# A change to a kernel

A Trainium2 kernel in raw Bass. Each change is traced through the code before it is run; then its result is given, and at the end why.

## The inputs

From the reference program:

~~~python
kernel_name = 'mk_prb_d1_jaxref_r4_58ec1c'
~~~

The reference program's inputs, by name, type and shape:

~~~text
L0_attn_inputs_q: float32 [16, 512, 256]
L0_attn_Wq: float32 [256, 256]
L0_attn_bq: float32 [256]
L0_attn_Wk: float32 [256, 256]
L0_attn_bk: float32 [256]
L0_attn_Wv: float32 [256, 256]
L0_attn_bv: float32 [256]
L0_attn_Wo: float32 [256, 256]
L0_attn_bo: float32 [256]
L0_ffn_w_in: float32 [1024, 256]
L0_ffn_w_out: float32 [256, 512]
L0_ffn_w1: float32 [1024, 256]
L0_ffn_w2: float32 [8, 256, 512]
L0_ffn_wg: float32 [2, 256]
L0_ffn_we: float32 [8, 256]
L0_ffn_gb: float32 [2]
L0_ffn_eb: float32 [8]
~~~

## The kernel

This version passes the check below. Parts that the changes do not touch are left out, as marked.

~~~python
import numpy as np
import concourse.bass as bass
from concourse import mybir
from contextlib import ExitStack
def layer_program(nc, x, w_k, w_v, w_q, w_o, w_in, w_out, w_exp, w_rt, b_q, b_kl, b_o,
                  c_stay, c_round, out):
    f32, f32r, bf16, i32 = mybir.dt.float32, mybir.dt.float32r, mybir.dt.bfloat16, mybir.dt.int32
    ALU = mybir.AluOpType
    ACT = mybir.ActivationFunctionType
    AX = mybir.AxisListType.X
    P = 128
    HP = 32
    QG = P // HP
    B, S, D = 16, 512, 256
    N = B * S
    TB = S // P
    DC = D // P
    HC = 4
# ... lines 19 to 21 left out
    NSLOT = 32
    TILES = (N + NCLS * (P - 1)) // P
    NH = (TILES + TB - 1) // TB
    NT = NH * TB
    GT = 2 * TB
    NG = (TILES + GT - 1) // GT
    LAST_TILES = TILES - (NG - 1) * GT
    CAP = N + P
    SENT = NCLS * CAP
    ROWS = SENT + P
    H1 = 512
    W1 = 2 * 1024
# ... lines 34 to 40 stand in the diff
    ctx = ExitStack()
    with ctx:
        def sb(name, shape, dt):
            return ctx.enter_context(nc.sbuf_tensor(name, shape, dt))
        def sem(name):
            return ctx.enter_context(nc.semaphore(name))
        def pair(name, shape):
            return sb(name + "_hi", shape, f32r), sb(name + "_lo", shape, f32r)
        KL = D + 10
# ... lines 50 to 52 left out
        wout_hi, wout_lo = pair("wout", [P, HC, D])
        wexp_hi, wexp_lo = pair("wexp", [P, W1 + B * UNIT])
        wo = sb("wo", [P, DC, D], f32)
        wstage = sb("wstage", [P, 1024], f32)
        xt = sb("xt", [P, TB, D], f32)
        res = sb("res", [P, TB, D], f32)
        xn = xt
# ... lines 60 to 65 left out
        qn = kb[:, :, :].rearrange("p t n -> p (t n)").rearrange("p (c s) -> p c s", c=DC)
        phiq = sb("phiq", [P, DC, S], f32)
# ... lines 68 to 73 left out
        ident = stay[:, 0:P]
# ... lines 75 to 81 left out
        round_f = relut[:, 0, 0:3 * P]
# ... lines 83 to 86 left out
        bq = sb("bq", [P, DC], f32)
        nbq = sb("nbq", [P, DC], f32)
        bkl = sb("bkl", [P, KL], f32)
        bk, brt = bkl[:, 0:D], bkl[:, D:KL]
        bo_t = sb("bo_t", [P, D], f32)
        bo = bo_t[:, :]
        stats = sb("stats", [P, TB, 6], f32)
        mv = sb("mv", [P, TB, 2], f32)
# ... lines 95 to 100 stand in the diff
        kvT = sb("kvT", [P, DC, P], f32)
        rn = relut[:, 0, DC * P:(DC + 1) * P]
# ... lines 103 to 126 left out
        info = sb("info", [P, 4], f32)
        info_i = sb("info_i", [1, 3 * NT], i32)
        experts_i = info_i[:, 0:2 * NT].rearrange("p (t n) -> p t n", n=2)
        at_i = info_i[:, 2 * NT:3 * NT]
# ... lines 131 to 142 left out
        rh_hi = [xnT_hi[:, n, :].rearrange("p (j k) -> p j k", j=HC) for n in range(2)] + [h_hi[:, n, :].rearrange("p (j k) -> p j k", j=HC) for n in range(2)]
        rh_lo = [xnT_lo[:, n, :].rearrange("p (j k) -> p j k", j=HC) for n in range(2)] + [h_lo[:, n, :].rearrange("p (j k) -> p j k", j=HC) for n in range(2)]
        ring = [res[:, t, :] for t in range(TB)] + [relut[:, t // 2, (t % 2) * D:(t % 2 + 1) * D] for t in range(TB)]
# ... lines 146 to 150 left out
        sums = relut[:, 1, 352:352 + 4 * NSLOT].rearrange("p (n c) -> p n c", n=2)
# ... lines 152 to 156 left out
        bank = [ctx.enter_context(nc.psum_tensor(f"bank{i}", [P, 512], f32)) for i in range(8)]
        kv_w_ld = sem("kv_w_ld")
# ... lines 159 to 168 stand in the diff
        fill_st = sem("fill_st")
        w_round = sem("w_round")
        w_split = sem("w_split")
        ffn_split = sem("ffn_split")
        w1_split = sem("w1_split")
        fill_set = sem("fill_set")
        const_set = sem("const_set")
        pool_set = sem("pool_set")
# ... lines 177 to 188 left out
        nb_done = sem("nb_done")
# ... lines 190 to 198 left out
        sil_rdy = sem("sil_rdy")
        rsil_rdy = sem("rsil_rdy")
        hhi_rdy = sem("hhi_rdy")
# ... lines 202 to 207 stand in the diff
        xT_rdy = sem("xT_rdy")
        tlo = sem("tlo")
# ... lines 210 to 214 left out
        gate_rdy = sem("gate_rdy")
        rg_rdy = sem("rg_rdy")
        kvm_rdy = sem("kvm_rdy")
        var_rdy = sem("var_rdy")
        rank_rd = sem("rank_rd")
        row_rdy = sem("row_rdy")
        rn_rdy = sem("rn_rdy")
        qn_rdy = sem("qn_rdy")
        qlo_rdy = sem("qlo_rdy")
        mlo_rdy = sem("mlo_rdy")
# ... lines 225 to 227 left out
        t_link = sem("t_link")
        ystep = sem("ystep")
        infoi_rdy = sem("infoi_rdy")
# ... lines 231 to 233 left out
        rstd_rdy = sem("rstd_rdy")
# ... lines 235 to 241 left out
        out_st = [sem(f"out_st{t}") for t in range(GT)]
        idxc_rdy = sem("idxc_rdy")
        cur_rdy = sem("cur_rdy")
        tr_done = sem("tr_done")
# ... lines 246 to 251 stand in the diff
            if not isinstance(n, int) or n > 0:
                e.wait_ge(s, n)
        def wait_apart(e, s, n):
            wait(e, s, n)
            if not isinstance(n, int):
                e.sem_inc(passed, 1)
# ... lines 258 to 260 left out
        def first_row(b):
            return isinstance(b, int) and b == 0
# ... lines 263 to 267 left out
        def flat(buf):
            return buf[:, :, :].rearrange("p t n -> p (t n)")
        def by_chunk(cols, n):
            return cols.rearrange("p (c n) -> p c n", n=n)
        stage_kv = [
# ... lines 273 to 276 left out
        stage_q = [(by_chunk(expt[:, 0, :], D), w_q, wq_hi[:, :, :], wq_lo[:, :, :])]
        stage_in = [
            (flat(res), w_in[:, 0, :], win_hi[:, 0, :], win_lo[:, 0, :]),
            (flat(phiq), w_in[:, 1, :], win_hi[:, 1, :], win_lo[:, 1, :]),
        ]
        w1_parts = [wstage[:, :], flat(gated)]
# ... lines 283 to 288 stand in the diff
            return x[bass.ds(b, 1), :, :].rearrange("o (t p) d -> p (o t) d", p=P)
        def mm3(e, to, w_hi, w_lo, m_hi_, m_lo_, first_, last_, free=False):
            e.matmul(to, w_hi, m_hi_, start=first_, stop=False, skip_group_check=free)
            e.matmul(to, w_hi, m_lo_, start=False, stop=False, skip_group_check=free)
            return e.matmul(to, w_lo, m_hi_, start=False, stop=last_, skip_group_check=free)
        def pieces(e, at, t, first):
            for i in range(first, first + 2):
                e.dma_start(hb[t][32 * i:32 * i + 32, :].rearrange("p (b f) -> p b f", b=TB),
# ... lines 297 to 344 stand in the diff
            for n in range(NCLS + 1):
                if n < NCLS:
                    g, k = divmod(n, NCLS // 2)
                    j, i = PAIRS[k]
                    end = sp.value_load(ends[0:1, 16 * g + 4 * j + i:16 * g + 4 * j + i + 1], min_val=0, max_val=SENT)
                    tail = bass.ds(end, P)
# ... lines 351 to 353 left out
            sp.wait_ge(wexp_split, B)
# ... lines 355 to 377 left out
        def _(pe):
# ... lines 379 to 392 left out
            def hidden(j, banks):
                for half in range(2):
                    lo = half * 512 + j * P
                    for c in range(DC):
                        mm = mm3(pe, bank[banks[half]][:, :], win_hi[:, c, lo:lo + P], win_lo[:, c, lo:lo + P],
                                 xnT_hi[:, c, :], xnT_lo[:, c, :], c == 0, c == DC - 1)
                mm.then_inc(hid_done, 1)
            def routed(t, banks):
                for half in range(2):
                    for c in range(DC):
                        mm = mm3(pe, bank[banks[half]][:, :], xnT_hi[:, c, t * P:(t + 1) * P], xnT_lo[:, c, t * P:(t + 1) * P],
                                 w1_hi[:, c, half * H1:(half + 1) * H1], w1_lo[:, c, half * H1:(half + 1) * H1], c == 0, c == DC - 1)
                mm.then_inc(rh_done, 1)
            def batch(b, last):
                for t in range(TB):
                    if t == 0:
                        wait(pe, rg_rdy, TB * b)
                    x_hi, x_lo = xnT_hi[:, :, t * P:(t + 1) * P], xnT_lo[:, :, t * P:(t + 1) * P]
                    for c in range(DC):
                        if t == 0:
                            pe.wait_ge(tlo, DC * b + c + 1)
# ... lines 414 to 419 stand in the diff
                        mm = mm3(pe, bank[7 if t < 2 else 0][:, (t % 2) * D:(t % 2 + 1) * D], x_hi[:, c, :], x_lo[:, c, :],
                                 wkv_hi[:, c, KL:KL + D], wkv_lo[:, c, KL:KL + D], t % 2 == 0 and c == 0, c == DC - 1, True)
# ... lines 422 to 428 stand in the diff
                    for c in range(DC):
                        mm = mm3(pe, bank[4 + o][:, :], wq_hi[:, c, o * P:(o + 1) * P], wq_lo[:, c, o * P:(o + 1) * P],
                                 xnT_hi[:, c, :], xnT_lo[:, c, :], c == 0, c == DC - 1)
                    mm.then_inc(q_done, 1)
                if first_row(b):
                    pe.wait_ge(ffn_split, 1)
                    pe.wait_ge(const_set, 1)
                wait(pe, base_rdy, DC * b)
# ... lines 437 to 440 left out
                for c in range(DC):
                    for t in range(TB):
                        for n in range(QG):
                            at = c * P + n * HP
                            mm = pe.matmul(bank[2][n * HP:(n + 1) * HP, c * (HP + 1):(c + 1) * (HP + 1)], phik[:, t, at:at + HP],
# ... lines 446 to 455 left out
                W = NSLOT
                pe.matmul(bank[5][:, 256:256 + TB * W], triones[:, 0, :], oh[:, :, :].rearrange("p t c -> p (t c)"),
                          start=True, stop=False, skip_group_check=True)
                for n in range(TB, 0, -1):
                    o = 256 + (TB + 1 - n) * W
                    mm = pe.matmul(bank[5][:, o:o + n * W], triones[:, 1, :], oh[:, 0:n, :].rearrange("p t c -> p (t c)"),
                                   start=False, stop=(n == 1), skip_group_check=True)
# ... lines 463 to 478 stand in the diff
                pe.wait_ge(rg_rdy, TB * b + 1)
# ... lines 480 to 510 stand in the diff
                        for j in js:
                            mm3(pe, y(t), h_hi[:, j, t * P:(t + 1) * P], h_lo[:, j, t * P:(t + 1) * P],
                                wout_hi[:, j, :], wout_lo[:, j, :], t % 2 == 0 and j == 0, False, True)
                pe.wait_ge(mlo_rdy, b + 1)
                pe.wait_ge(qlo_rdy, DC * (b + 1))
                pe.wait_ge(hlo_rdy, HC * (b + 1))
                for t in range(TB):
# ... lines 518 to 520 left out
                    mm = mm3(pe, y(t), h_hi[:, 3, t * P:(t + 1) * P], h_lo[:, 3, t * P:(t + 1) * P],
# ... lines 522 to 529 left out
            pe.wait_ge(infoi_rdy, 1)
            pe.wait_ge(rsil_rdy, TB * B)
            pe.wait_ge(rg_rdy, TB * B)
            expert_regs = [nc.alloc_registers(f"expert{n}", [mybir.EngineType.PE]) for n in range(2 * GT)]
            def experts_in(q, half):
                nc.regs_load(expert_regs[2 * TB * half:2 * TB * (half + 1)],
                             experts_i[:, bass.ds(q * TB, TB), :].rearrange("p t n -> p (t n)"))
            def group(g, last):
                tiles = LAST_TILES if last else GT
# ... lines 539 to 556 stand in the diff
        @block.scalar
        def _(act):
            def high_parts(stage):
                for buf, _, hi, _ in stage:
                    act.copy(hi, buf).then_inc(w_round, 1)
            def first_high():
                for c in range(DC):
                    act.wait_ge(t_done, c + 1)
                    act.copy(xnT_hi[:, c, :], bank[2 + 2 * c][:, :]).then_inc(thi, 1)
            def t_high(b):
                act.wait_ge(xT_rdy, 2 * b)
                act.wait_ge(hid_done, HC * b)
# ... lines 569 to 574 stand in the diff
                act.activation(gated[:, j % 2, :], bank[gate_bank][:, :], ACT.Silu).then_inc(sil_rdy, 1)
            def high(b, j):
                act.wait_ge(gate_rdy, HC * b + j + 1)
                act.copy(h_hi[:, j, :], gated[:, j % 2, :]).then_inc(hhi_rdy, 1)
            def routed_silu(b, t, gate_bank):
                act.wait_ge(rh_done, TB * b + t + 1)
# ... lines 581 to 587 stand in the diff
                    wait(act, acc_done, b)
                    act.copy(v[:, 2 * i:2 * i + 2, :, :, 0:HP].rearrange("p t c h n -> p (t c h) n"),
                             bank[7 if i == 0 else 0][:, :].rearrange("p (o n) -> p o n", n=HP)).then_inc(v_rdy, 1)
                    act.wait_ge(kb_rdy, TB * b + 2 * i + 2)
                    wait(act, hs_st, 16 * TB * b)
                    src = kb[:, 2 * i:2 * i + 2, :].rearrange("p t n -> p (t n)")
# ... lines 594 to 604 stand in the diff
                    act.activation(expt[:, o, :], bank[4 + o][:, :], ACT.Relu, bias=nbq[:, o:o + 1], scale=-1.0).then_inc(neg_rdy, 1)
                    act.activation(relut[:, o, :], bank[4 + o][:, :], ACT.Relu, bias=bq[:, o:o + 1])
                    act.wait_ge(neg_rdy, 4 * b + o + 3)
                    act.activation(expt[:, o, :], expt[:, o, :], ACT.Exp, scale=-1.0).then_inc(eq_rdy, 1)
                wait(act, y_done, DC * b)
# ... lines 610 to 615 stand in the diff
                act.wait_ge(acc_done, b + 1)
                act.wait_ge(phiq_rdy, DC * (b + 1))
# ... lines 618 to 626 stand in the diff
                silu(b, 2, 0)
                high(b, 2)
                silu(b, 3, 3)
# ... lines 630 to 641 stand in the diff
            rounds(act, batch, B)
            def high_tile(t, g):
                act.wait_ge(tr_done, GT * g + t + 1)
                wait(act, sw_done, GT * g + t - 3)
                act.copy(rh_hi[t % TB], hT[t % 2]).then_inc(thi2, 1)
            def group(g, last):
                tiles = LAST_TILES if last else GT
# ... lines 649 to 664 left out
            act.wait_ge(hid_done, HC * B)
            act.wait_ge(rh_done, TB * B)
            high_tile(0, 0)
            act.wait_ge(qlo_rdy, DC * B)
            for t in range(2, TB):
                pieces(act, rows_at[t], t, 2)
            rounds(act, group, NG)
# ... lines 672 to 677 stand in the diff
                state[:] = n, 0
            def link(ins):
# ... lines 680 to 686 stand in the diff
                    if first_row(b):
                        dve.wait_ge(x0_ld[t], 16)
                    ins = dve.bn_stats(stats[:, t, :], xt[:, t, :])
# ... lines 690 to 699 stand in the diff
                    dve.tensor_scalar(phik[:, t, :].rearrange("p (c i k) -> p c i k", c=DC, k=32),
                                      xt[:, t, :].rearrange("p (i c k) -> p c i k", c=DC, k=32),
                                      mv[:, t, 0:1], rstd[:, t:t + 1], ALU.subtract, ALU.mult).then_inc(xn_rdy, 1)
            def normalise(b):
                dve.wait_ge(rstd_rdy, b + 1)
                for t in range(TB):
                    ins = dve.tensor_scalar(xn[:, t, :], xt[:, t, :], mv[:, t, 0:1], rstd[:, t:t + 1], ALU.subtract, ALU.mult)
                ins.then_inc(xn_rdy, 1)
# ... lines 708 to 788 left out
            def routed_gate(b, t, up_bank):
                dve.wait_ge(rsil_rdy, TB * b + t + 1)
                dve.tensor_tensor(hs[t], hs[t], bank[up_bank][:, :], ALU.mult).then_inc(rg_rdy, 1)
            def batch(b, last):
# ... lines 793 to 797 left out
                def phi_k(i):
                    dve.wait_ge(ek_rdy, 2 * b + i + 1)
                    wait(dve, acc_done, b)
                    wait(dve, hs_st, 16 * TB * b)
                    dve.scalar_tensor_tensor(phik[:, 2 * i:2 * i + 2, :].rearrange("p t n -> p (t n)"),
                                             kb[:, 2 * i:2 * i + 2, :].rearrange("p t n -> p (t n)"), 0.0,
                                             expt[:, i, :], ALU.max, ALU.add).then_inc(phik_rdy, 1)
                if not first_row(b):
                    if not last:
                        norm(b + 1)
# ... lines 808 to 813 stand in the diff
                logits_in(b)
                phi_k(1)
                probabilities(b)
                wait(dve, rt_done, b)
                best_two(b)
                if first_row(b):
                    dve.wait_ge(ffn_split, HC)
# ... lines 821 to 834 left out
                for c in range(DC):
                    ins = dve.scalar_tensor_tensor(kvm[:, c, :], bv[:, c, :], ksum[:, c:c + 1], acc[:, c, 0:HP],
# ... lines 837 to 843 left out
                if last:
                    dve.wait_ge(wexp_split, B)
                    dve.wait_ge(rank_rd, B)
# ... lines 847 to 849 left out
                wait(dve, m_done, b)
                for i in range(4):
# ... lines 852 to 859 stand in the diff
                dve.wait_ge(kstep, KS * b + 4)
# ... lines 861 to 864 left out
                dve.scalar_tensor_tensor(rn, rhigh, low_row, rn, ALU.mult, ALU.add).then_inc(kstep, 1)
# ... lines 866 to 892 stand in the diff
                    x_transposed(b + 1, 1)
                    t_low(b + 1)
                if last:
                    for t in range(2):
                        transposed(t, 0)
# ... lines 898 to 910 stand in the diff
                step(dve.tensor_copy(sums[:, 0, NSLOT:], cnt_i[:, :]))
                a, k = 0, 1
                while k < NSLOT:
# ... lines 914 to 920 stand in the diff
                dve.tensor_tensor(memt[:, 1, :], memb[:, :], slot_eb, ALU.mult)
                step(dve.scalar_tensor_tensor(memt[:, 2, :], first, -float(P), slot_rel, ALU.mult, ALU.add))
                step(dve.scalar_tensor_tensor(memt[:, 2, :], memt[:, 2, :], part128, memb[:, :], ALU.add, ALU.mult))
                step(dve.tensor_reduce(info[:, 0:3], memt, AX, ALU.add))
                dve.tensor_scalar(info[:, 2:3], info[:, 2:3], float(SENT), None, ALU.add).then_inc(info_rdy, 1)
            def low_parts(stage, n):
                for buf, _, hi, lo in stage:
                    n += 1
                    dve.wait_ge(w_round, n)
                    ins = dve.tensor_tensor(lo, buf, hi.bitcast(f32), ALU.subtract)
                ins.then_inc(w_split, 1)
            def transposed(t, g):
                dve.wait_ge(h_ld[t % TB], 64 * (2 * g + t // TB + 1))
                wait(dve, tlo2, GT * g + t - 1)
                dve.transpose(hT[t % 2].rearrange("p j (b k) -> p b j k", b=TB),
                              hb[t % TB].rearrange("p (b j k) -> p b j k", b=TB, j=HC)).then_inc(tr_done, 1)
            def low(t, g):
                dve.wait_ge(thi2, GT * g + t + 1)
                dve.tensor_tensor(rh_lo[t % TB], hT[t % 2], rh_hi[t % TB].bitcast(f32), ALU.subtract).then_inc(tlo2, 1)
            dve.memset(triones[:, 1, :], 1.0).then_inc(warm_set, 1)
            dve.memset(v[:, :, :, :, HP:HP + 1].rearrange("p t c h n -> p (t c h) n"), 1.0)
            dve.memset(kvT[:, :, :], 0.0)
# ... lines 943 to 952 stand in the diff
            dve.tensor_copy(triones[:, 0, :], tri_f)
            dve.tensor_copy(spread[:, :, :], spread_f)
# ... lines 955 to 968 stand in the diff
                    if t < GT:
                        step(t, g)
                    else:
                        step(t - GT, g + 1)
            def group(g, last):
                tiles = LAST_TILES if last else GT
# ... lines 975 to 985 stand in the diff
            low(2, 0)
            dve.wait_ge(base_st, 16 * B)
            dve.wait_ge(m_done, B)
            rounds(dve, group, NG)
        @block.gpsimd
        def _(pool):
            pool.memset(fill[:, :, 1:4], 0).then_inc(fill_set, 1)
            pool.memset(fill[:, :, 0:1], N).then_inc(fill_set, 1)
            pool.memset(mhalf[:, :], -0.5).then_inc(pool_set, 1)
            pool.memset(rows[:, :, 3:4], 0).then_inc(pool_set, 1)
            pool.wait_ge(pool_set, 2)
            def reciprocal_root(b):
                pool.wait_ge(var_rdy, b + 1)
                pool.tensor_tensor(rstd[:, :], var[:, :], mhalf[:, :], ALU.pow).then_inc(rstd_rdy, 1)
# ... lines 1000 to 1016 left out
            def batch(b, last):
                def scatter(d, src, t, done):
                    pool.indirect_dma_start(d, bass.IndirectOffsetOnAxis(ap=pos_i[:, t:t + 1], axis=0), src, None).then_inc(done, 16)
                def biased():
                    pool.wait_ge(r_ld, 16 * (b + 1))
                    for t in range(TB):
                        ins = pool.tensor_tensor(res[:, t, :], res[:, t, :], bo, ALU.add)
                    ins.then_inc(res_rdy, 1)
                if not first_row(b):
                    if not last:
                        reciprocal_root(b + 1)
                    biased()
                    split(b, b * UNIT + W1, UNIT)
                if last:
                    pool.wait_ge(wexp_split, B)
                    pool.memset(zeros, 0.0).then_inc(zero_set, 1)
# ... lines 1033 to 1055 stand in the diff
                return [of[:, k * 256:(k + 1) * 256] for k in range(n)]
            def low_part(buf, hi, lo, done):
# ... lines 1058 to 1078 stand in the diff
                for t in range(TB):
                    wait_apart(pool, out_st[TB * half + t], 16 * g)
                pool.tensor_copy(cur[:, half, :, :], tab[:, bass.ds((2 * g + half) * TB, TB), :]).then_inc(cur_rdy, 1)
                wait_apart(pool, cur_rdy, 2 * g + half + 1)
                pool.tensor_copy(idx_cur[:, half, :], cur[:, half, :, 0]).then_inc(idxc_rdy, 1)
            def scatter(g, t):
                if t % TB == 0:
                    wait_apart(pool, idxc_rdy, 2 * g + t // TB + 1)
                wait_apart(pool, ysum, GT * g + t + 1)
# ... lines 1088 to 1101 left out
def constants(bv):
    P, D, N = 128, 256, 8192
    p = np.arange(P)
    ident = np.eye(P, dtype=np.float32)
# ... lines 1106 to 1161 left out
~~~

## The check

Each version is built for the chip and then run in the instruction-level simulator with its race detector on. The run must end, and the outputs must be finite and agree with the reference within bounds. A version can fail by a data race, a semaphore race, a deadlock, NaN or inf, wrong values, a read of memory that it has not written, or a refusal by the build. The simulator fills memory that was never written with NaN and refuses most reads of bytes that still belong to an earlier tile. The race detector takes semaphore waits and drains, with what follows from them, as order. Queue order serves between TensorE's matmuls and transposes, except in the row-tile case below; on another engine it does not order a compute instruction's write after an earlier compute instruction's read, whatever the distance. It also counts as data races, when nothing orders them, two engines on one PSUM bank and 32-partition quadrant, reads included; two matmuls from different row tiles of one tiling mode into one bank and quadrant; and two Pool instructions in which different Q7 cores both read or both write the same 16 partitions, the cores being counted from each operand's start partition. A wait on an engine's compute instruction covers its earlier compute instructions. Most reads of SBUF or PSUM bytes last written under another tensor's name are refused, padding included.

## Change 1, to the kernel above

~~~diff
--- before.py
+++ after.py
@@ -34,7 +34,7 @@
     UNIT = E * HC * D // B
     KS = 7
     EPS_LN, EPS_N = 1e-5, 1e-6
-    WARM = 56
+    WARM = 64
     h_d = nc.dram_tensor("h_d", (ROWS, H1), f32, kind="Internal").ap()
     tab_d = nc.dram_tensor("tab_d", (ROWS, 4), i32, kind="Internal").ap()
     xn_d = nc.dram_tensor("xn_d", (S, D), f32, kind="Internal").ap()
@@ -95,6 +95,7 @@
         var = sb("var", [P, TB], f32)
         mhalf = sb("mhalf", [P, TB], f32)
         rstd = sb("rstd", [P, TB], f32)
+        nmean = sb("nmean", [P, TB], f32)
         ksum = sb("ksum", [P, DC], f32)
         khead = sb("khead", [P, DC, 32], f32)
         kvm = relut[:, 0, 0:DC * HP].rearrange("p (c n) -> p c n", c=DC)
@@ -159,10 +160,11 @@
         q_w_ld = sem("q_w_ld")
         in_w_ld = sem("in_w_ld")
         out_w_ld = sem("out_w_ld")
-        w1_ld = sem("w1_ld")
+        w1_ld = [sem(f"w1_ld{n}") for n in range(2)]
         x_ld = sem("x_ld")
         x0_ld = [sem(f"x0_ld{t}") for t in range(TB)]
         stay_ld = sem("stay_ld")
+        c_ld = sem("c_ld")
         warm_set = sem("warm_set")
         r_ld = sem("r_ld")
         w_ld = sem("w_ld")
@@ -202,6 +204,7 @@
         qhi_rdy = sem("qhi_rdy")
         mhi_rdy = sem("mhi_rdy")
         kvT_rdy = sem("kvT_rdy")
+        centred = sem("centred")
         xn_rdy = sem("xn_rdy")
         xn_st = sem("xn_st")
         xn_ld = sem("xn_ld")
@@ -246,6 +249,7 @@
         thi2 = sem("thi2")
         tlo2 = sem("tlo2")
         sw_done = sem("sw_done")
+        half_done = sem("half_done")
         ysum = sem("ysum")
         block = ctx.enter_context(nc.Block())
         def wait(e, s, n):
@@ -283,6 +287,8 @@
         stage_w1 = [(w1_parts[n], w_exp[:, n * 1024:(n + 1) * 1024], wexp_hi[:, n * 1024:(n + 1) * 1024],
                      wexp_lo[:, n * 1024:(n + 1) * 1024]) for n in range(2)]
         stage_out = [(by_chunk(wstage[:, :], D), w_out, wout_hi[:, :, :], wout_lo[:, :, :])]
+        wout_hi_, wout_lo_ = flat(wout_hi), flat(wout_lo)
+        stage_flat_out = [(wstage[:, :], w_out, wout_hi_, wout_lo_)]
         def out_rows(b):
             return out[bass.ds(b * S, S), :].rearrange("(t p) d -> p t d", p=P)
         def x_rows(b):
@@ -297,48 +303,55 @@
                             h_d[bass.ds(at, P), i * P:(i + 1) * P].rearrange("(b p) f -> p b f", b=TB)).then_inc(h_ld[t], 16)
         @block.sync
         def _(sp):
-            for t in range(TB):
+            for t in (0, 2):
                 sp.dma_start(xt[:, t, :], x[0, t * P:(t + 1) * P, :]).then_inc(x0_ld[t], 16)
             def loads(done, pairs, stage):
                 for to, of in [(buf, of) for buf, of, _, _ in stage] + pairs:
                     sp.dma_start(to, of).then_inc(done, 16)
             sp.dma_start(stay[:, :], c_stay).then_inc(stay_ld, 16)
-            loads(q_w_ld, [(bkl[:, :], b_kl), (bq[:, :], b_q), (round_f, c_round)], stage_q)
+            loads(q_w_ld, [], stage_q)
+            loads(c_ld, [(bkl[:, :], b_kl), (bq[:, :], b_q)], [])
             loads(in_w_ld, [], stage_in)
-            loads(w1_ld, [], stage_w1)
+            loads(c_ld, [(round_f, c_round)], [])
+            sp.wait_ge(xn_rdy, TB)
+            sp.dma_start(xt[:, :, :], x_rows(1)).then_inc(x_ld, 16)
+            for n in range(2):
+                loads(w1_ld[n], [], stage_w1[n:n + 1])
             loads(out_w_ld, [(bo, b_o), (wo[:, :, :], w_o)], [])
             sp.wait_ge(fill_set, 2)
             for c in range(NCLS):
                 sp.dma_start(tab_d[c * CAP:(c + 1) * CAP, :].rearrange("(p n) w -> p n w", p=P), fill[:, :, :]).then_inc(fill_st, 16)
             sp.dma_start(tab_d[SENT:ROWS, :], fill[:, 0, :]).then_inc(fill_st, 16)
+            def next_rows(b):
+                wait_apart(sp, xn_rdy, TB + b + 1)
+                sp.dma_start(xn_d.rearrange("(t p) d -> p t d", p=P), xn[:, :, :]).then_inc(xn_st, 16)
+                wait_apart(sp, xn_st, 16 * (b + 1))
+                for i in range(4):
+                    sp.dma_start(xt[32 * i:32 * i + 32, :, :].rearrange("p t d -> p (t d)").rearrange("p (b f) -> p b f", f=D // 4),
+                                 xn_d[:, i * (D // 4):(i + 1) * (D // 4)].rearrange("(b p) f -> p b f", p=32)).then_inc(xn_ld, 16)
             def load(b, last):
-                if not last:
-                    if first_row(b):
-                        sp.wait_ge(xn_rdy, TB)
-                    else:
+                def unit():
+                    sp.dma_start(wstage[:, 0:UNIT], w_exp[:, bass.ds(b * UNIT + W1, UNIT)]).then_inc(w_ld, 16)
+                if first_row(b):
+                    sp.wait_ge(w1_split, 1)
+                    loads(out_w_ld, [], stage_out)
+                    sp.wait_ge(ffn_split, HC)
+                    sp.dma_start(res[:, :, :], x_rows(0)).then_inc(r_ld, 16)
+                    next_rows(0)
+                    sp.wait_ge(ffn_split, HC + 1)
+                    unit()
+                else:
+                    if not last:
                         wait_apart(sp, xT_rdy, 2 * b)
-                    sp.dma_start(xt[:, :, :], x_rows(b + 1)).then_inc(x_ld, 16)
-                if first_row(b):
-                    sp.wait_ge(ffn_split, HC)
-                else:
+                        sp.dma_start(xt[:, :, :], x_rows(b + 1)).then_inc(x_ld, 16)
                     wait_apart(sp, base_rdy, DC * b)
                     sp.dma_start(out_rows(b - 1), res[:, :, :]).then_inc(base_st, 16)
                     wait_apart(sp, base_st, 16 * b)
-                sp.dma_start(res[:, :, :], x_rows(b)).then_inc(r_ld, 16)
-                if first_row(b):
-                    sp.wait_ge(w1_split, 1)
-                    loads(out_w_ld, [], stage_out)
-                    sp.wait_ge(ffn_split, HC + 1)
-                else:
+                    sp.dma_start(res[:, :, :], x_rows(b)).then_inc(r_ld, 16)
                     sp.wait_ge(wexp_split, b)
-                sp.dma_start(wstage[:, 0:UNIT], w_exp[:, bass.ds(b * UNIT + W1, UNIT)]).then_inc(w_ld, 16)
-                if not last:
-                    wait_apart(sp, xn_rdy, TB + b + 1)
-                    sp.dma_start(xn_d.rearrange("(t p) d -> p t d", p=P), xn[:, :, :]).then_inc(xn_st, 16)
-                    wait_apart(sp, xn_st, 16 * (b + 1))
-                    for i in range(4):
-                        sp.dma_start(xt[32 * i:32 * i + 32, :, :].rearrange("p t d -> p (t d)").rearrange("p (b f) -> p b f", f=D // 4),
-                                     xn_d[:, i * (D // 4):(i + 1) * (D // 4)].rearrange("(b p) f -> p b f", p=32)).then_inc(xn_ld, 16)
+                    unit()
+                    if not last:
+                        next_rows(b)
             rounds(sp, load, B)
             sp.wait_ge(zero_set, 1)
             sp.wait_ge(ends_rdy, 1)
@@ -414,6 +427,8 @@
                         mm = mm3(pe, bank[t][:, 0:KL], x_hi[:, c, :], x_lo[:, c, :],
                                  wkv_hi[:, c, 0:KL], wkv_lo[:, c, 0:KL], c == 0, c == DC - 1)
                     mm.then_inc(k_done, 1)
+                    if first_row(b) and t == 0:
+                        pe.wait_ge(w_split, 2)
                     if t == 2:
                         pe.wait_ge(kb_rdy, TB * b + 1)
                     for c in range(DC):
@@ -422,7 +437,7 @@
                     if t % 2 == 1:
                         mm.then_inc(v_done, 1)
                 if first_row(b):
-                    pe.wait_ge(w_split, 2)
+                    pe.wait_ge(w_split, 3)
                 for o in range(DC):
                     if o == 1:
                         wait(pe, base_rdy, DC * b - 1)
@@ -463,16 +478,19 @@
                 mm.then_inc(rt_done, 1)
                 pe.wait_ge(phiq_rdy, DC * (b + 1))
                 pe.wait_ge(kstep, KS * b + 2)
-                pe.wait_ge(gate_rdy, HC * b + 1)
+                pe.wait_ge(sil_rdy, HC * b + 1)
                 for c in range(DC):
                     for t in range(TB):
                         mm = pe.matmul(bank[6][32 * t:32 * t + 32, 0:P], khead[:, c, :], phiq[:, c, t * P:(t + 1) * P],
                                        start=(c == 0), stop=(c == DC - 1))
                 mm.then_inc(nb_done, 1)
                 pe.wait_ge(kstep, KS * b + 3)
+                pe.wait_ge(gate_rdy, HC * b + 1)
                 routed(1, (7, 2))
                 pe.wait_ge(gate_rdy, HC * b + 2)
                 routed(2, (0, 1))
+                pe.wait_ge(rsil_rdy, TB * b + 2)
+                routed(3, (3, 7))
                 if first_row(b):
                     pe.wait_ge(out_w_ld, 16 * 3)
                 pe.wait_ge(kvT_rdy, b + 1)
@@ -480,31 +498,27 @@
                 for c in range(DC):
                     mm = pe.matmul(bank[4][:, c * D:(c + 1) * D], kvT[:, c, :], wo[:, c, :], start=True, stop=True)
                 mm.then_inc(m_done, 1)
-                pe.wait_ge(rg_rdy, TB * b + 2)
-                routed(3, (3, 7))
                 pe.wait_ge(rn_rdy, b + 1)
                 for c in range(DC):
                     mm = pe.matmul(bank[(6, 2)[c]][:, :], spread[:, c, :], qn_hi[:, 1, :], start=True, stop=True)
                     mm.then_inc(nb_done, 1)
                 pe.wait_ge(rg_rdy, TB * b + 3)
                 hidden(2, (0, 1))
+                pe.wait_ge(rg_rdy, TB * (b + 1))
+                hidden(3, (3, 7))
                 if last:
                     pe.wait_ge(info_rdy, 1)
-                    pe.wait_ge(rank_rd, B)
+                    pe.wait_ge(mlo_rdy, B)
                     for n in range(3):
-                        mm = pe.matmul(bank[5][0:1, n * NT:(n + 1) * NT], info[0:NT, n:n + 1], ident[0:NT, 0:NT],
+                        mm = pe.matmul(bank[4][0:1, n * NT:(n + 1) * NT], info[0:NT, n:n + 1], ident[0:NT, 0:NT],
                                        start=True, stop=True)
                     mm.then_inc(info_done, 1)
-                pe.wait_ge(rg_rdy, TB * (b + 1))
-                hidden(3, (3, 7))
                 pe.wait_ge(qn_rdy, DC * (b + 1))
                 def y(t):
                     return bank[5 + t // 2][:, (t % 2) * D:(t % 2 + 1) * D]
                 pe.wait_ge(rank_rd, b + 1)
                 if first_row(b):
                     pe.wait_ge(ffn_split, HC + 1)
-                if last:
-                    pe.wait_ge(infoi_rdy, 1)
                 for js in ((0, 1), (2,)):
                     pe.wait_ge(hlo_rdy, HC * b + js[-1] + 1)
                     for t in range(TB):
@@ -539,18 +553,21 @@
                 for t in range(tiles):
                     at = [nc.snap(r, [mybir.EngineType.PE], min_val=0, max_val=(E - 1) * HC * D)
                           for r in expert_regs[2 * t:2 * t + 2]]
-                    wait(pe, ysum, GT * g + t - 7)
+                    apart = last and t == tiles - 1
+                    wait(pe, ysum, GT * g + t - (6 if apart else 7))
                     if first_row(g) and t in (5, 6):
                         pe.wait_ge(base_rdy, DC * B - 6 + t)
                     pe.wait_ge(tlo2, GT * g + t + 1)
                     for n in range(2):
                         for j in range(HC):
                             off = at[n] + (W1 + j * D)
-                            mm = mm3(pe, bank[t][:, n * D:(n + 1) * D], rh_hi[t % TB][:, j, :], rh_lo[t % TB][:, j, :],
+                            mm = mm3(pe, bank[t + n if apart else t][:, n * D:(n + 1) * D], rh_hi[t % TB][:, j, :], rh_lo[t % TB][:, j, :],
                                      wexp_hi[:, bass.ds(off, D)], wexp_lo[:, bass.ds(off, D)],
-                                     n == 0 and j == 0, j == HC - 1, True)
+                                     (n == 0 or apart) and j == 0, j == HC - 1, True)
                         if n == 0 and t % TB == 0 and not last:
                             experts_in(2 * g + t // TB + 1, 1 - t // TB)
+                        if n == 0 and apart:
+                            mm.then_inc(half_done, 1)
                     mm.then_inc(sw_done, 1)
             experts_in(0, 0)
             rounds(pe, group, NG)
@@ -569,6 +586,15 @@
                 act.wait_ge(rh_done, TB * b)
                 for c in range(DC):
                     act.copy(xnT_hi[:, c, :], xT[:, c, :]).then_inc(thi, 1)
+            def second_normalise():
+                act.wait_ge(rstd_rdy, 2)
+                for t in range(TB):
+                    ins = act.activation(xt[:, t, :], xt[:, t, :], ACT.Identity, bias=nmean[:, t:t + 1])
+                ins.then_inc(centred, 1)
+                act.wait_ge(centred, 1)
+                for t in range(TB):
+                    ins = act.activation(xn[:, t, :], xt[:, t, :], ACT.Identity, scale=rstd[:, t:t + 1])
+                ins.then_inc(xn_rdy, 1)
             def silu(b, j, gate_bank):
                 act.wait_ge(hid_done, HC * b + j + 1)
                 wait(act, hlo_rdy, HC * b + j - 1)
@@ -581,7 +607,7 @@
                 act.activation(hs[t], bank[gate_bank][:, :], ACT.Silu).then_inc(rsil_rdy, 1)
             def batch(b, last):
                 if first_row(b):
-                    act.wait_ge(w_split, 2)
+                    act.wait_ge(w_split, 3)
                     act.wait_ge(const_set, 1)
                 for i in range(2):
                     act.wait_ge(v_done, 2 * b + i + 1)
@@ -594,11 +620,14 @@
                     act.activation(expt[:, i, :], src, ACT.Relu, scale=-1.0).then_inc(neg_rdy, 1)
                     act.wait_ge(neg_rdy, 4 * b + i + 1)
                     act.activation(expt[:, i, :], expt[:, i, :], ACT.Exp, scale=-1.0).then_inc(ek_rdy, 1)
-                if first_row(b):
-                    act.wait_ge(w1_ld, 16 * 2)
-                    high_parts(stage_w1)
+                    if first_row(b) and i == 0:
+                        act.wait_ge(w1_ld[0], 16)
+                        high_parts(stage_w1[0:1])
                 act.wait_ge(lg_rdy, b + 1)
                 act.activation(ex[:, :, :], lg[:, :, :], ACT.Exp).then_inc(ex_rdy, 1)
+                if first_row(b):
+                    act.wait_ge(w1_ld[1], 16)
+                    high_parts(stage_w1[1:2])
                 for o in range(DC):
                     act.wait_ge(q_done, DC * b + o + 1)
                     act.wait_ge(phik_rdy, 2 * b + o + 1)
@@ -610,6 +639,10 @@
                 if first_row(b):
                     act.wait_ge(w1_split, 2)
                 silu(b, 0, 6)
+                if first_row(b):
+                    second_normalise()
+                    act.wait_ge(out_w_ld, 16 * 3)
+                    high_parts(stage_flat_out)
                 high(b, 0)
                 silu(b, 1, 0)
                 high(b, 1)
@@ -618,9 +651,9 @@
                 routed_silu(b, 0, 3)
                 routed_silu(b, 1, 7)
                 routed_silu(b, 2, 0)
+                routed_silu(b, 3, 3)
                 act.wait_ge(m_done, b + 1)
                 act.copy(m_hi[:, :, :].rearrange("p c n -> p (c n)"), bank[4][:, :]).then_inc(mhi_rdy, 1)
-                routed_silu(b, 3, 3)
                 for c in range(DC):
                     act.wait_ge(qn_rdy, DC * b + c + 1)
                     act.copy(qn_hi[:, c, :], qn[:, c, :]).then_inc(qhi_rdy, 1)
@@ -630,12 +663,14 @@
                 high(b, 3)
                 if not last:
                     t_high(b + 1)
+            for t in (1, 3):
+                act.dma_start(xt[:, t, :], x[0, t * P:(t + 1) * P, :]).then_inc(x0_ld[t], 16)
             for buf, of, _, _ in stage_kv:
                 act.dma_start(buf, of).then_inc(kv_w_ld, 16)
             act.wait_ge(kv_w_ld, 16 * 3)
             high_parts(stage_kv)
             first_high()
-            act.wait_ge(q_w_ld, 16 * 4)
+            act.wait_ge(q_w_ld, 16)
             high_parts(stage_q)
             act.wait_ge(in_w_ld, 16 * 2)
             high_parts(stage_in)
@@ -672,6 +707,7 @@
         @block.vector
         def _(dve):
             LN_LINKS, RT_LINKS = 2, 21
+            TOTAL = 1
             PER = LN_LINKS + RT_LINKS
             state = [0, 0]
             def start(n):
@@ -680,7 +716,7 @@
                 ins.then_inc(v_link, 1)
                 state[1] += 1
                 dve.wait_ge(v_link, state[0] + state[1])
-            def norm(b):
+            def stats_in(b):
                 if not first_row(b):
                     dve.wait_ge(x_ld, 16 * b)
                 for t in range(TB):
@@ -690,10 +726,16 @@
                 link(ins)
                 if not isinstance(b, int):
                     dve.sem_inc(passed, 1)
+            def norm_out(b, centre=False):
                 for t in range(TB):
                     ins = dve.bn_aggr(mv[:, t, :], stats[:, t, :])
                 link(ins)
+                if centre:
+                    dve.tensor_scalar(nmean[:, :], mv[:, :, 0], -1.0, None, ALU.mult)
                 dve.tensor_scalar(var[:, :], mv[:, :, 1], EPS_LN, None, ALU.add).then_inc(var_rdy, 1)
+            def norm(b):
+                stats_in(b)
+                norm_out(b)
             def first_normalise():
                 dve.wait_ge(rstd_rdy, 1)
                 for t in range(TB):
@@ -808,6 +850,10 @@
                     base(b - 1)
                 for t in range(TB):
                     k_in(t)
+                    if first_row(b) and t == 2:
+                        stats_in(1)
+                    if first_row(b) and t == 3:
+                        norm_out(1, True)
                     if t == 1 and not first_row(b) and not last:
                         normalise(b + 1)
                 phi_k(0)
@@ -852,8 +898,6 @@
                     rows = slice(HP * i, HP * i + HP)
                     ins = dve.transpose(kvT[rows, :, HP * i:HP * i + HP], kvm[rows, :, :])
                 ins.then_inc(kvT_rdy, 1)
-                if first_row(b):
-                    norm(1)
                 routed_gate(b, 1, 2)
                 dve.wait_ge(nb_done, 3 * b + 1)
                 dve.tensor_scalar(rn, bank[6][:, 0:P], EPS_N, None, ALU.max).then_inc(kstep, 1)
@@ -866,27 +910,27 @@
                 dve.wait_ge(kstep, KS * b + 7)
                 dve.tensor_tensor(rdiag, rn.unsqueeze(1).broadcast_to([P, TB, P]),
                                   own_block.unsqueeze(2).broadcast_to([P, TB, P]), ALU.mult).then_inc(rn_rdy, 1)
+                routed_gate(b, 2, 1)
+                if last:
+                    tiles_of_slots()
+                routed_gate(b, 3, 7)
                 if last:
                     tile_list()
-                routed_gate(b, 2, 1)
+                for c in range(DC):
+                    dve.wait_ge(nb_done, 3 * b + 2 + c)
+                    dve.tensor_tensor(qn[:, c, :], phiq[:, c, :], bank[(6, 2)[c]][:, :], ALU.mult).then_inc(qn_rdy, 1)
                 dve.wait_ge(mhi_rdy, b + 1)
                 mflat = "p c n -> p (c n)"
                 dve.tensor_tensor(m_lo[:, :, :].rearrange(mflat), bank[4][:, :], m_hi[:, :, :].rearrange(mflat).bitcast(f32),
                                   ALU.subtract).then_inc(mlo_rdy, 1)
-                routed_gate(b, 3, 7)
-                for c in range(DC):
-                    dve.wait_ge(nb_done, 3 * b + 2 + c)
-                    dve.tensor_tensor(qn[:, c, :], phiq[:, c, :], bank[(6, 2)[c]][:, :], ALU.mult).then_inc(qn_rdy, 1)
-                if first_row(b):
-                    normalise(1)
                 gate(b, 2, 1)
                 for c in range(DC):
                     dve.wait_ge(qhi_rdy, DC * b + c + 1)
                     dve.tensor_tensor(qn_lo[:, c, :], qn[:, c, :], qn_hi[:, c, :].bitcast(f32), ALU.subtract).then_inc(qlo_rdy, 1)
                 if last:
                     dve.wait_ge(info_done, 1)
-                    dve.tensor_copy(experts_i.rearrange("p t n -> p n t"), bank[5][0:1, 0:2 * NT].rearrange("p (n t) -> p n t", n=2))
-                    dve.tensor_copy(at_i, bank[5][0:1, 2 * NT:3 * NT]).then_inc(infoi_rdy, 1)
+                    dve.tensor_copy(experts_i.rearrange("p t n -> p n t"), bank[4][0:1, 0:2 * NT].rearrange("p (n t) -> p n t", n=2))
+                    dve.tensor_copy(at_i, bank[4][0:1, 2 * NT:3 * NT]).then_inc(infoi_rdy, 1)
                 gate(b, 3, 7)
                 if not last:
                     x_transposed(b + 1, 0)
@@ -898,13 +942,13 @@
                     for t in range(2):
                         low(t, 0)
                     base(b)
-            def tile_list():
+            steps = [0]
+            def step(ins):
+                ins.then_inc(t_link, 1)
+                steps[0] += 1
+                dve.wait_ge(t_link, steps[0])
+            def tiles_of_slots():
                 dve.wait_ge(v_link, LN_LINKS + PER * (B - 1) + RT_LINKS)
-                steps = [0]
-                def step(ins):
-                    ins.then_inc(t_link, 1)
-                    steps[0] += 1
-                    dve.wait_ge(t_link, steps[0])
                 step(dve.scalar_tensor_tensor(cnt_i[:, :], run[:, :], float(P - 1), slot_row, ALU.add, ALU.subtract))
                 step(dve.tensor_single_scalar(cnt_i[:, :], cnt_i[:, :], 7, ALU.arith_shift_right))
                 dve.memset(sums[:, :, 0:NSLOT], 0.0)
@@ -914,7 +958,9 @@
                     step(dve.tensor_tensor(sums[:, 1 - a, NSLOT:], sums[:, a, NSLOT:],
                                            sums[:, a, NSLOT - k:2 * NSLOT - k], ALU.add))
                     a, k = 1 - a, 2 * k
-                first, end = sums[:, a, NSLOT - 1:2 * NSLOT - 1], sums[:, a, NSLOT:]
+                assert a == TOTAL
+            def tile_list():
+                first, end = sums[:, TOTAL, NSLOT - 1:2 * NSLOT - 1], sums[:, TOTAL, NSLOT:]
                 step(dve.tensor_scalar(memb[:, :], first, part, None, ALU.is_le))
                 step(dve.scalar_tensor_tensor(memb[:, :], end, part, memb[:, :], ALU.is_gt, ALU.mult))
                 dve.tensor_tensor(memt[:, 0, :], memb[:, :], slot_ea, ALU.mult)
@@ -943,10 +989,11 @@
             start(0)
             norm(0)
             first_normalise()
-            low_parts(stage_kv, 0)
+            low_parts(stage_kv[0:2], 0)
             first_low()
+            low_parts(stage_kv[2:3], 2)
             low_parts(stage_q, len(stage_kv))
-            dve.wait_ge(q_w_ld, 16 * 4)
+            dve.wait_ge(c_ld, 16 * 3)
             dve.wait_ge(kv_w_ld, 16 * 3)
             dve.wait_ge(stay_ld, 16)
             dve.tensor_scalar(nbq[:, :], bq[:, :], -1.0, None, ALU.mult)
@@ -955,14 +1002,14 @@
             dve.tensor_copy(run[:, :], slot_row)
             dve.tensor_copy(tok[:, :], tok0).then_inc(const_set, 1)
             dve.wait_ge(const_set, 1)
-            dve.wait_ge(w_split, 2)
+            dve.wait_ge(w_split, 3)
             rounds(dve, batch, B)
-            def add(t, g, n):
+            def add(t, g, n, to):
                 wts = cur[:, t // TB, t % TB, :].bitcast(f32)
                 if n == 0:
-                    dve.tensor_scalar(ring[t], bank[t][:, 0:D], wts[:, 1:2], None, ALU.mult).then_inc(ystep, 1)
+                    dve.tensor_scalar(ring[t], bank[to][:, 0:D], wts[:, 1:2], None, ALU.mult).then_inc(ystep, 1)
                 else:
-                    dve.scalar_tensor_tensor(ring[t], bank[t][:, D:2 * D], wts[:, 2:3], ring[t],
+                    dve.scalar_tensor_tensor(ring[t], bank[to][:, D:2 * D], wts[:, 2:3], ring[t],
                                              ALU.mult, ALU.add).then_inc(ysum, 1)
             def ahead(step, t, g, last):
                 if not last or t < LAST_TILES:
@@ -975,11 +1022,16 @@
                 for t in range(tiles):
                     wait(dve, out_st[t], 16 * g)
                     dve.wait_ge(cur_rdy, 2 * g + t // TB + 1)
-                    dve.wait_ge(sw_done, GT * g + t + 1)
-                    add(t, g, 0)
+                    if last and t == tiles - 1:
+                        dve.wait_ge(half_done, 1)
+                    else:
+                        dve.wait_ge(sw_done, GT * g + t + 1)
+                    add(t, g, 0, t)
                     ahead(low, t + 3, g, last)
                     dve.wait_ge(ystep, GT * g + t + 1)
-                    add(t, g, 1)
+                    if last and t == tiles - 1:
+                        dve.wait_ge(sw_done, GT * g + t + 1)
+                    add(t, g, 1, t + 1 if last and t == tiles - 1 else t)
                     ahead(transposed, t + 4, g, last)
             transposed(2, 0)
             transposed(3, 0)
@@ -1033,23 +1085,25 @@
                 low(0, HC * b, hhi_rdy, hlo_rdy)
                 low(1, HC * b + 1, hhi_rdy, hlo_rdy)
                 if first_row(b):
-                    pool.wait_ge(out_w_ld, 16 * 3)
-                    high_part(wstage[:, :], wout_hi_)
-                    pool.wait_ge(pool_set, 3)
-                    low_part(wstage[:, :], wout_hi_, wout_lo_, ffn_split)
                     pool.wait_ge(fill_st, 16 * (NCLS + 1))
-                wait_apart(pool, row_rdy, b + 1)
-                for t in range(TB):
+                def row_out(t):
                     scatter(tab_d, rows[:, t, :], t, row_st)
-                if first_row(b):
-                    reciprocal_root(1)
-                    biased()
-                for t in range(TB):
+                def h_out(t):
                     wait_apart(pool, rg_rdy, TB * b + t + 1)
                     scatter(h_d, hs[t], t, hs_st)
+                wait_apart(pool, row_rdy, b + 1)
+                h_out(0)
+                h_out(1)
+                row_out(0)
+                row_out(1)
+                h_out(2)
+                row_out(2)
+                h_out(3)
+                row_out(3)
                 low(2, HC * b + 2, hhi_rdy, hlo_rdy)
                 low(3, HC * b + 3, hhi_rdy, hlo_rdy)
                 if first_row(b):
+                    biased()
                     split(0, W1, UNIT)
             reciprocal_root(0)
             def cut_in(of, n):
@@ -1058,21 +1112,23 @@
                 for b_, h_, l_ in zip(cut_in(buf, 4), cut_in(hi, 4), cut_in(lo, 4)):
                     ins = pool.tensor_tensor(l_, b_, h_.bitcast(f32), ALU.subtract)
                 ins.then_inc(done, 1)
-            def high_part(buf, hi):
-                for b_, h_ in zip(cut_in(buf, 4), cut_in(hi, 4)):
-                    ins = pool.tensor_copy(h_, b_)
-                ins.then_inc(pool_set, 1)
             first = len(stage_kv) + len(stage_q)
             pool.wait_ge(w_round, first + len(stage_in))
-            for j in range(HC):
+            def in_low(j):
                 for buf, _, hi, lo in stage_in:
                     for at in (j * P, 512 + j * P):
                         ins = pool.tensor_tensor(lo[:, at:at + P], buf[:, at:at + P], hi[:, at:at + P].bitcast(f32), ALU.subtract)
                 ins.then_inc(ffn_split, 1)
+            in_low(0)
+            in_low(1)
+            reciprocal_root(1)
             for n in range(2):
                 pool.wait_ge(w_round, first + len(stage_in) + n + 1)
                 low_part(stage_w1[n][0], stage_w1[n][2], stage_w1[n][3], w1_split)
-            wout_hi_, wout_lo_ = (w[:, :, :].rearrange("p c n -> p (c n)") for w in (wout_hi, wout_lo))
+            in_low(2)
+            in_low(3)
+            pool.wait_ge(w_round, first + len(stage_in) + len(stage_w1) + 1)
+            low_part(wstage[:, :], wout_hi_, wout_lo_, ffn_split)
             rounds(pool, batch, B)
             def entries(g, half):
                 wait_apart(pool, tab_ld, 16 * TB * (2 * g + half + 1))
~~~

### Trace

1. Hunks in order.
- WARM 56→64. New `nmean` [P,4] f32. `w1_ld` becomes two semaphores. New `c_ld`, `centred`, `half_done`, and flat views of wout.
- SP: xt loads split with ACT. q loads regrouped. x_rows(1), the w1 loads, stage_out and the residual load reordered; `next_rows`.
- PE: w_split 2/3; sil_rdy before bank 6; routed(3) and hidden(3) moved earlier; info matmuls into bank 4; last tile over two banks.
- ACT: `second_normalise`, stage_w1 halves, stage_flat_out, routed_silu(3) earlier.
- DVE: stats_in(1)/norm_out(1) inside the k_in loop, tile_list cut in two, qn before m_lo, last-tile adds.
- Pool: reciprocal_root(1) early, scatters interleaved, biased later.

2. Loading semaphores. `q_w_ld` gets one DMA, and ACT waits 16. `c_ld` gets bkl, bq and round_f, 48, and DVE waits `16 * 3`, the total. ACT reads bq as a bias with no wait of its own on c_ld; its `const_set` wait follows DVE's c_ld wait, so bq is ordered. `out_w_ld` gets bo, wo and stage_out, 48. Pool lost its own out_w_ld wait, yet biased reads bo: Pool waits w_round for the wout part, which ACT raises after `act.wait_ge(out_w_ld, 16 * 3)`. That holds.

3. w_round: kv 3, q 1, in 2, w1 2, out 1, all on ACT. Pool waits 6, 7, 8, 9 in that order. DVE waits 1, 2, then 3, then 4, and w_split reaches 1, 2, 3. PE waits 2 after the first K product and 3 before Q; ACT and DVE wait 3 before overwriting staging. Which weights form `stage_kv[0:2]` is left out; the wait for 2 before the V product fits the third being w_v.

4. wstage in batch 0. It holds w1 part 0, and SP loads stage_out after w1_split 1. Pool's first low_part read it after w_round 7, which covers ACT's copy. `unit()` overwrites it after ffn_split 5, after ACT's wout copy (w_round 9) and Pool's subtraction. gated holds w1 part 1; ACT waits w1_split 2 before silu(0). res and phiq hold win until in_low(3); SP waits ffn_split 4 before the residual load, and DVE waits 4. All close.

5. Deadlock in the first batch? Pool: in_low(0), in_low(1), then var_rdy 2. That comes from norm_out(1) after k_in(3), which needs K products, x_ld 16 and no later Pool work. x_ld comes after xn_rdy 4, set by first_normalise. Pool then needs w_round 7 (ACT after ek part 0) and 8 (ACT after lg_rdy, from DVE before its ffn_split wait). in_low(2), in_low(3) follow and DVE continues. PE needs ffn_split 1 early, already given. ACT second_normalise needs rstd_rdy 2, already given, then out_w_ld 48, which needs w1_split 1. No cycle appears.

6. second_normalise: is xt ready and free? ACT waits rstd_rdy 2; behind it stand var_rdy 2, nmean (issued earlier on DVE) and DVE's x_ld wait. bn_stats reads were linked before bn_aggr. The first pass writes x−mean in place, `centred` is waited, and the second scales by rstd: the same function. Four DVE increments plus one from ACT bring xn_rdy to 5. Could DVE's normalise(2) supply the fifth? It needs x_ld 32, then xT_rdy 2, xn_ld, and finally SP's xn_rdy 5 wait; that order is closed. The same chain protects rstd and var before root(2).

7. Same-engine writes: norm_out(1) rewrites mv after first_normalise read it. The link on bn_stats in between waits for a later DVE instruction, which covers those reads. v_link totals stay 2 + 21 per batch, and batch 0 now has the order of the middle ones; the tile-list wait keeps its value.

8. PE banks. The nb product overwrites bank 6 after sil_rdy, and silu(0) read bank 6. The other half of hidden(0) is unprinted; gate_rdy 1 is still waited before routed(1,(7,2)), fitting bank 7. routed(3,(3,7)) follows rsil_rdy 2, and routed_silu(0,3) and routed_silu(1,7) are exactly the readers. The spread products write banks 6 and 2; the dropped rg_rdy 2 wait covered routed_gate(1,2), but rn_rdy comes later on DVE and covers it. hidden(2) keeps rg_rdy 3, and hidden(3) keeps rg_rdy 4. The Trainium skill states that two engines on one bank and quadrant collide; each pair here has a semaphore.

9. Steady-state cycle? ACT: routed_silu(0..3), m copy, qn_hi. PE: routed(1..3), m, spread, hidden(2), hidden(3). DVE: routed_gate(1), rn, routed_gate(2), routed_gate(3), qn, m_lo. Each wait points backward: rn_rdy precedes gate 2, nb precedes qn, m_done needs no mhi. hs[3] is written earlier; its storage is unprinted, but ACT already waits acc_done and phiq_rdy before all four.

10. Last batch. info goes to bank 4 after info_rdy and mlo_rdy 16, so both readers of m are finished. DVE m_lo precedes its info_done wait, so there is no cycle. Bank 4 is next written in groups after infoi_rdy 1. y uses banks 5 and 6, so its dropped infoi wait is unneeded. Prefix sums: k = 1, 2, 4, 8, 16, five flips, a = 1 = TOTAL. `steps` is shared, so t_link counts continue. The aliases of memt are left out.

11. Final tile. With 8 experts, NCLS is 12: TILES = 9716 // 128 = 75, NG = 10, LAST_TILES = 3. Tile t = 2 uses banks 2 and 3. ysum 72+2−6 = 68 covers tile 67, the previous user of bank 3. The n = 1 chain starts with start=True. DVE reads bank 2 after half_done while PE writes bank 3, then bank 3 after sw_done 75. `ahead(low, 5)` is skipped.

12. Pool: rg_rdy precedes each h scatter, row_rdy precedes both kinds, fill_st stays ahead. biased after low(3) is needed only by the next batch's base. xt tiles 1 and 3 from ACT still raise x0_ld[t], which DVE waits for.

13. Forecast: no fault follows from the printed lines. The riskiest new access is ACT's in-place work on xt with a second engine raising xn_rdy; `act.wait_ge(rstd_rdy, 2)` and SP's xn_rdy 5 wait close it. Residual risk is in unprinted aliases. A pass is expected.

Verdict before the run: it passes the check (chance of passing: 80 in 100).

### Result

The version passed the check. It also gave the right result on a Trainium2 chip.

## Why change 1 passed

A near version failed with a data race:

~~~text
PsumBankConflict: PSUM bank conflict (core 0): DVE READ(bank2) and the earlier PE WRITE(bank2) both use PSUM bank 2, partitions 0-31, and nothing orders them: the earlier instruction is PE instruction #6307 and engine DVE is only synchronized with PE instructions through #6295.
Prior Instruction I-3437 :  PE Matmult out=[dt.float32@bank2_set+256:[[512, 128], [1, 256]]] in=[dt.float32r@wexp_hi_set:R[PE_tmp_3431][[10240, 128], [1, 256]], dt.float32r@h_lo_set+384:[[2048, 128], [1, 128]]] start_tensor_calc=False stop_tensor_calc=True tile_size=(128, 128) tile_position=(0, 0)  update:S[sw_done]++1
[cut]
~~~

From that version to this one:

~~~diff
--- before.py
+++ after.py
@@ -554,5 +554,6 @@
                     at = [nc.snap(r, [mybir.EngineType.PE], min_val=0, max_val=(E - 1) * HC * D)
                           for r in expert_regs[2 * t:2 * t + 2]]
-                    wait(pe, ysum, GT * g + t - 7)
+                    apart = last and t == tiles - 1
+                    wait(pe, ysum, GT * g + t - (6 if apart else 7))
                     if first_row(g) and t in (5, 6):
                         pe.wait_ge(base_rdy, DC * B - 6 + t)
@@ -561,10 +562,10 @@
                         for j in range(HC):
                             off = at[n] + (W1 + j * D)
-                            mm = mm3(pe, bank[t][:, n * D:(n + 1) * D], rh_hi[t % TB][:, j, :], rh_lo[t % TB][:, j, :],
+                            mm = mm3(pe, bank[t + n if apart else t][:, n * D:(n + 1) * D], rh_hi[t % TB][:, j, :], rh_lo[t % TB][:, j, :],
                                      wexp_hi[:, bass.ds(off, D)], wexp_lo[:, bass.ds(off, D)],
-                                     n == 0 and j == 0, j == HC - 1, True)
+                                     (n == 0 or apart) and j == 0, j == HC - 1, True)
                         if n == 0 and t % TB == 0 and not last:
                             experts_in(2 * g + t // TB + 1, 1 - t // TB)
-                        if n == 0 and last and t == tiles - 1:
+                        if n == 0 and apart:
                             mm.then_inc(half_done, 1)
                     mm.then_inc(sw_done, 1)
@@ -1004,10 +1005,10 @@
             dve.wait_ge(w_split, 3)
             rounds(dve, batch, B)
-            def add(t, g, n):
+            def add(t, g, n, to):
                 wts = cur[:, t // TB, t % TB, :].bitcast(f32)
                 if n == 0:
-                    dve.tensor_scalar(ring[t], bank[t][:, 0:D], wts[:, 1:2], None, ALU.mult).then_inc(ystep, 1)
+                    dve.tensor_scalar(ring[t], bank[to][:, 0:D], wts[:, 1:2], None, ALU.mult).then_inc(ystep, 1)
                 else:
-                    dve.scalar_tensor_tensor(ring[t], bank[t][:, D:2 * D], wts[:, 2:3], ring[t],
+                    dve.scalar_tensor_tensor(ring[t], bank[to][:, D:2 * D], wts[:, 2:3], ring[t],
                                              ALU.mult, ALU.add).then_inc(ysum, 1)
             def ahead(step, t, g, last):
@@ -1026,10 +1027,10 @@
                     else:
                         dve.wait_ge(sw_done, GT * g + t + 1)
-                    add(t, g, 0)
+                    add(t, g, 0, t)
                     ahead(low, t + 3, g, last)
                     dve.wait_ge(ystep, GT * g + t + 1)
                     if last and t == tiles - 1:
                         dve.wait_ge(sw_done, GT * g + t + 1)
-                    add(t, g, 1)
+                    add(t, g, 1, t + 1 if last and t == tiles - 1 else t)
                     ahead(transposed, t + 4, g, last)
             transposed(2, 0)
~~~

The easiest place to break is the last tile, where DVE begins `add(t, g, 0, t)` after `half_done`, while PE still runs the n = 1 products. In the near version both halves of that tile stayed in `bank[t]`. The message shows DVE reading bank 2 against PE #6307, which writes at offset 256 and carries `sw_done`. DVE was ordered only through #6295. The gap of 12 is the second half, HC × 3 = 4 × 3 matmuls, so #6295 is the `half_done` matmul.

The deciding rule is in the check's text and in the Trainium skill's PSUM page: two engines on one bank and quadrant conflict, disjoint columns included.

Here `bank[t + n if apart else t]` puts the halves of t = 2 in banks 2 and 3, and DVE reads bank 3 only after `sw_done`. Three companion edits keep this sound. The `ysum` wait becomes 72 + 2 − 6 = 68, which covers tile 67, bank 3's previous user. `(n == 0 or apart) and j == 0` gives the second chain its own start. `t + 1 if last and t == tiles - 1 else t` points the second add at bank 3.

The trace in hindsight. The forecast was right. Step 11 decided it: separate banks, ysum 68, a fresh start, and `half_done` then `sw_done`. Its E and NCLS come from left-out lines, but the message's row of 10240 = 2048 + 8 × 1024 confirms eight experts, and its bank 2 confirms t = 2.



Step 13 ranked the in-place work on xt as riskiest, while the near run broke at the last tile. Steps 3 (`stage_kv`), 7 (the RT links), 8 (the other banks of `hidden(0)` and `routed(0)`), 10 (aliases of memt) and 12 (who needs `biased`) rested partly on left-out lines. The pass settles those doubts for the check, and the run on the chip gave the right result.

To carry over. When a reader is released halfway through a tile's matmuls, check that the remaining matmuls write another PSUM bank or quadrant, and, where the bank changes, that this bank's previous reader, its start flag and the second read's bank index were all changed to match.
